# Splitting the last FFN residual and the last output store into per-row-tile steps, with new signals from the tensor engine through the vector engine to the store queue

A Trainium2 kernel in raw Bass, reviewed for correctness before it was run.

## The reference

~~~python
import numpy as np
import jax
import jax.numpy as jnp
def _softmax(x, axis=-1):
    return jax.nn.softmax(x, axis=axis)
def _gelu(x):
    return jax.nn.gelu(x, approximate=True)
def _silu(x):
    return jax.nn.silu(x)
def _sigmoid(x):
    return jax.nn.sigmoid(x)
def _layernorm(x, axis=-1, eps=1e-05):
    m = jnp.mean(x, axis=axis, keepdims=True)
    v = jnp.var(x, axis=axis, keepdims=True)
    return (x - m) / jnp.sqrt(v + eps)
def _scatter_add(tgt, idx, src, axis=0):
    return tgt.at[idx].add(src)
def _segment_sum(src, seg, n):
    return jax.ops.segment_sum(src, seg, n)
kernel_name = 'mk_macaron_d1_jaxref_r8_60d043'
def setup_inputs(seed: int=0):
    np.random.seed(seed)
    _w = jnp.asarray
    def _L0_attn_setup():
        import jax, jax.numpy as jnp
        import numpy as np
        B, N, DIM = (2, 256, 256)
        HEADS, DIM_HEAD, GQA = (16, 64, 4)
        KV_HEADS = HEADS // GQA
        DIM_INNER = HEADS * DIM_HEAD
        KV_INNER = KV_HEADS * DIM_HEAD
        THETA = 10000.0
        def _rotate_half(t):
            t1, t2 = jnp.split(t, 2, axis=-1)
            return jnp.concatenate([-t2, t1], axis=-1)
        key = jax.random.key(seed)
        k1, k2, k3 = jax.random.split(key, 3)
        x = jax.random.normal(k1, (B, N, DIM), dtype=jnp.float32)
        gamma = jnp.ones((DIM,), dtype=jnp.float32)
        w_qkv = jax.random.normal(k2, (DIM, DIM_INNER + 2 * KV_INNER), dtype=jnp.float32) * DIM ** (-0.5)
        w_out = jax.random.normal(k3, (DIM_INNER, DIM), dtype=jnp.float32) * DIM_INNER ** (-0.5)
        return {'x': x, 'gamma': gamma, 'w_qkv': w_qkv, 'w_out': w_out}
    _L0_attn_in = _L0_attn_setup()
    def _L0_ffn_setup():
        import jax, jax.numpy as jnp
        import numpy as np
        DIM_IN = 256
        DIM_HIDDEN = 1024
        key = jax.random.key(seed)
        k_x, k_g, k_u, k_d = jax.random.split(key, 4)
        s_in = 1.0 / np.sqrt(DIM_IN)
        s_hid = 1.0 / np.sqrt(DIM_HIDDEN)
        x = jax.random.normal(k_x, (4, 256, DIM_IN), dtype=jnp.float32)
        w_gate = jax.random.uniform(k_g, (DIM_HIDDEN, DIM_IN), jnp.float32, -s_in, s_in)
        w_up = jax.random.uniform(k_u, (DIM_HIDDEN, DIM_IN), jnp.float32, -s_in, s_in)
        w_down = jax.random.uniform(k_d, (DIM_IN, DIM_HIDDEN), jnp.float32, -s_hid, s_hid)
        return {'x': x, 'w_gate': w_gate, 'w_up': w_up, 'w_down': w_down}
    _L0_ffn_in = _L0_ffn_setup()
    _d = {'L0_attn_x': _L0_attn_in['x'], 'L0_attn_gamma': _L0_attn_in['gamma'], 'L0_attn_w_qkv': _L0_attn_in['w_qkv'], 'L0_attn_w_out': _L0_attn_in['w_out'], 'L0_ffn_w_gate': _L0_ffn_in['w_gate'], 'L0_ffn_w_up': _L0_ffn_in['w_up'], 'L0_ffn_w_down': _L0_ffn_in['w_down']}
    _x0 = _d['L0_attn_x']
    _d['L0_attn_x'] = jax.random.normal(jax.random.fold_in(jax.random.key(seed), 1), (8, 256, 256), dtype=_x0.dtype)
    del _x0
    return _d
def reference(L0_attn_x, L0_attn_gamma, L0_attn_w_qkv, L0_attn_w_out, L0_ffn_w_gate, L0_ffn_w_up, L0_ffn_w_down):
    def _L0_attn_ref(x, gamma, w_qkv, w_out):
        import jax, jax.numpy as jnp
        import numpy as np
        B, N, DIM = (2, 256, 256)
        HEADS, DIM_HEAD, GQA = (16, 64, 4)
        KV_HEADS = HEADS // GQA
        DIM_INNER = HEADS * DIM_HEAD
        KV_INNER = KV_HEADS * DIM_HEAD
        THETA = 10000.0
        def _rotate_half(t):
            t1, t2 = jnp.split(t, 2, axis=-1)
            return jnp.concatenate([-t2, t1], axis=-1)
        b, n, _ = x.shape
        norm = jnp.linalg.norm(x, axis=-1, keepdims=True)
        x_n = x / jnp.maximum(norm, 1e-12) * DIM ** 0.5 * gamma
        qkv = (x_n @ w_qkv).reshape(b, n, HEADS + 2 * KV_HEADS, DIM_HEAD)
        q = qkv[..., :HEADS, :]
        k = qkv[..., HEADS:HEADS + KV_HEADS, :]
        v = qkv[..., HEADS + KV_HEADS:, :]
        pos = jnp.arange(n, dtype=jnp.float32)
        inv_freq = THETA ** (-(jnp.arange(0, DIM_HEAD, 2, dtype=jnp.float32) / DIM_HEAD))
        freqs = pos[:, None] * inv_freq[None, :]
        rot = jnp.concatenate([freqs, freqs], axis=-1)[:, None, :]
        cos, sin = (jnp.cos(rot), jnp.sin(rot))
        q = q * cos + _rotate_half(q) * sin
        k = k * cos + _rotate_half(k) * sin
        k = jnp.tile(k, (1, 1, GQA, 1))
        v = jnp.tile(v, (1, 1, GQA, 1))
        q = q * DIM_HEAD ** (-0.5)
        sim = jnp.einsum('bihd,bjhd->bhij', q, k)
        causal_mask = jnp.triu(jnp.ones((n, n), dtype=bool), 1)
        sim = jnp.where(causal_mask, -jnp.finfo(sim.dtype).max, sim)
        attn = jax.nn.softmax(sim, axis=-1)
        out = jnp.einsum('bhij,bjhd->bihd', attn, v)
        out = out.reshape(b, n, DIM_INNER)
        return out @ w_out
    def _L0_ffn_ref(x, w_gate, w_up, w_down):
        import jax, jax.numpy as jnp
        import numpy as np
        DIM_IN = 256
        DIM_HIDDEN = 1024
        gate = jnp.einsum('bsd,hd->bsh', x, w_gate)
        up = jnp.einsum('bsd,hd->bsh', x, w_up)
        gated = jax.nn.silu(gate) * up
        return jnp.einsum('bsh,dh->bsd', gated, w_down)
    x = L0_attn_x
    x = x + 0.5 * _L0_ffn_ref(_layernorm(x, axis=-1), L0_ffn_w_gate, L0_ffn_w_up, L0_ffn_w_down)
    x = x + _L0_attn_ref(_layernorm(x, axis=-1), L0_attn_gamma, L0_attn_w_qkv, L0_attn_w_out)
    x = x + 0.5 * _L0_ffn_ref(_layernorm(x, axis=-1), L0_ffn_w_gate, L0_ffn_w_up, L0_ffn_w_down)
    return x
_drawn_inputs = setup_inputs
def setup_inputs(seed=0):
    import zlib
    import numpy as np
    out = dict(_drawn_inputs(seed))
    spreads = {'L0_attn_gamma': (1.0, 0.2)}
    factors = {}
    for name, (base, spread) in spreads.items():
        noise = np.random.default_rng([zlib.crc32(name.encode()), seed]).standard_normal(out[name].shape)
        drawn = base * np.exp(spread * noise) if base else spread * noise
        out[name] = jnp.asarray(drawn.astype(out[name].dtype))
    for name, factor in factors.items():
        out[name] = (out[name] * factor).astype(out[name].dtype)
    return out
~~~

## The kernel before

This version passed the check below.

Parts that the change does not touch are left out, as marked.

~~~python
import numpy as np
import concourse.bass as bass
from concourse import mybir
from contextlib import ExitStack
F32 = mybir.dt.float32
F32R = mybir.dt.float32r
ALU = mybir.AluOpType
ACT = mybir.ActivationFunctionType
BATCH, SEQ, DIM = 8, 256, 256
HEADS, KV_HEADS, DH = 16, 4, 64
GROUP = HEADS // KV_HEADS
HID = 1024
P = 128
NT = SEQ // P
KC = DIM // P
QKV = (HEADS + 2 * KV_HEADS) * DH
PAIRS = HID // (2 * P)
OC = HEADS * DH // P
MASKED = -3.0e38
EPS = 1e-5
NORM_MIN = 1e-12
GROUPS = NT * KV_HEADS
def key_blocks(n):
    return n // KV_HEADS + 1
TRANSPOSES = dict(opening=22, turn=21, ending=20)
# ... lines 26 to 44 left out
JOBS = dict(T=TRANSPOSES["turn"], Q=6, S=GROUPS, V=GROUPS, OT=GROUPS // 2, Y=NT, F=2 * PAIRS, D=2, LN=3, X=1)
def build(nc, x, w_gate, w_up, w_down, w_qkv, w_out, gamma, rope, mask, eye, out):
    ctx = ExitStack()
    with ctx:
        def sb(name, shape, dt=F32):
            return ctx.enter_context(nc.sbuf_tensor(name, shape, dt))
        raised = {}
        def sig(name, per_turn=0):
            semaphore = ctx.enter_context(nc.semaphore(name))
# ... lines 54 to 56 left out
        up_w = [sb(f"up_{s}", [P, KC, HID], F32R) for s in ("hi", "lo")]
        down_w = [sb(f"down_{s}", [P, HID // P, DIM], F32R) for s in ("hi", "lo")]
        qkv_w = [sb(f"qkv_{s}", [P, KC, QKV], F32R) for s in ("hi", "lo")]
        out_w = [sb(f"out_{s}", [P, OC, DIM], F32R) for s in ("hi", "lo")]
        gamma_sb = sb("gamma_sb", [P, KC])
        rope_sb = sb("rope_sb", [P, NT, 2, DH])
        mask_sb = sb("mask_sb", [P, SEQ])
        eye_sb = sb("eye_sb", [P, P])
        exponent = sb("exponent", [P, 2, NT])
        x_in = sb("x_in", [P, NT, DIM])
        x1_next = sb("x1_next", [P, NT, DIM])
        x1 = sb("x1", [P, NT, DIM])
        x2 = sb("x2", [P, NT, DIM])
        y_out = sb("y_out", [P, NT, DIM])
        xn = sb("xn", [P, NT, DIM])
        xf_t = [sb(f"xf_t_{s}", [P, KC, SEQ], F32R) for s in ("hi", "lo")]
        xa_t = [sb(f"xa_t_{s}", [P, KC, SEQ], F32R) for s in ("hi", "lo")]
# ... lines 74 to 90 left out
        with nc.sbuf_tensor("rope_c", [P, 2, 8, DH], F32) as rope_c:
            with nc.sbuf_tensor("rope_s", [P, 2, 8, DH], F32) as rope_s:
# ... lines 93 to 98 left out
        bank = [ctx.enter_context(nc.psum_tensor(f"bank{i}", [P, 512], F32)) for i in range(8)]
        Q_BANKS, S_BANKS, Y_BANKS, T_BANKS = (0, 1, 4), (0, 1), (0, 1), (2, 3)
        O_BANK, G_BANK, U_BANK, D_BANK = 4, 5, 6, 7
        def t_bank(c):
            return bank[T_BANKS[(c["T"] - c["T0"]) % 2]]
        eye_in, gamma_in, rope_in = sig("eye_in"), sig("gamma_in"), sig("rope_in")
        w_in = [sig(f"w_in{i}") for i in range(4)]
        w_hi, w_lo, w_lo_pool = sig("w_hi"), sig("w_lo"), sig("w_lo_pool")
        exponents_set, zeros_set = sig("exponents_set"), sig("zeros_set")
        x0_loaded, x_loaded = sig("x0_loaded"), sig("x_loaded", 16)
        x_sent = sig("x_sent", 16)
        x1_kept = sig("x1_kept", 1)
        ln_var = sig("ln_var", JOBS["LN"])
        ln_pow = sig("ln_pow", JOBS["LN"])
        xn_ready = sig("xn_ready", JOBS["LN"])
        t_ready, t_hi, t_lo = (sig(n, JOBS["T"]) for n in ("t_ready", "t_hi", "t_lo"))
        q_ready = sig("q_ready", 6)
        rope_mul, rope_sum = sig("rope_mul", 6), sig("rope_sum", 6)
        v_done = sig("v_done", NT)
        s_ready, s_used = sig("s_ready", 2 * GROUPS), sig("s_used", 2 * GROUPS)
        low_copied, low_masked = (sig(n, 2 * KV_HEADS) for n in ("low_copied", "low_masked"))
        e_done, r_done, p_done = (sig(n, GROUPS) for n in ("e_done", "r_done", "p_done"))
        o_ready, o_small, o_sum = (sig(n, JOBS["V"]) for n in ("o_ready", "o_small", "o_sum"))
        o_hi, o_lo = (sig(n, JOBS["OT"]) for n in ("o_hi", "o_lo"))
        y_ready, y_used = sig("y_ready", NT), sig("y_used", NT)
        g_ready, u_ready, th_done, gate_used, mul_done, h_hi, h_lo, dn_done = (
            sig(n, JOBS["F"]) for n in
            ("g_ready", "u_ready", "th_done", "gate_used", "mul_done", "h_hi", "h_lo", "dn_done"))
        d_used = sig("d_used", JOBS["D"])
        DVE_OWN = 3 * 2 + 4 + NT
        dve_own = sig("dve_own", DVE_OWN)
        def piece(w, dst, part, k=None):
            return w[part], [d[part] for d in dst], k
        every, width = slice(None), QKV // 2
        halves = [slice(0, HID // 2), slice(HID // 2, HID)]
        chunk_halves = [slice(0, HID // P // 2), slice(HID // P // 2, HID // P)]
        pieces = [piece(w, dst, (every, every, h)) for h in halves for w, dst in ((w_gate, gate_w), (w_up, up_w))]
        pieces += [piece(w_down, down_w, (every, h, every)) for h in chunk_halves]
        pieces += [piece(w_qkv, qkv_w, (every, slice(k, k + 1), slice(i, i + width)), k)
                   for k in range(KC) for i in (0, width)]
        pieces += [piece(w_out, out_w, (every, h, every)) for h in chunk_halves]
        W_GATE_UP, W_QKV, W_ALL = 4, 6 + 2 * KC, len(pieces)
        ON_POOL = [i for i in range(W_GATE_UP, W_ALL) if pieces[i][2] is None]
        def lo_done(i):
            before = sum(j <= i for j in ON_POOL)
            return (w_lo_pool, before) if i in ON_POOL else (w_lo, i + 1 - before)
        def stage(i):
            _, a, n = pieces[i][0].shape
            return probs[:, i % 4].rearrange("p g k -> p (g k)")[:, 0:a * n].rearrange("p (a n) -> p a n", a=a)
        block = ctx.enter_context(nc.Block())
        @block.sync
        def _(sp):
            turn = Turn(raised)
            def rows(array, m):
                return array[bass.ds(m, 1)].rearrange("o (t p) d -> p (o t) d", p=P)
            sp.dma_start(x2[:], rows(x, 0)).then_inc(x0_loaded, 16)
            for i, (src, _, _) in enumerate(pieces):
                if i >= 4:
                    sp.wait_ge(*lo_done(i - 4))
                sp.dma_start(stage(i), src).then_inc(w_in[i % 4], 16)
                if i == 0:
                    sp.dma_start(eye_sb[:], eye).then_inc(eye_in, 16)
                    sp.dma_start(gamma_sb[:], gamma).then_inc(gamma_in, 16)
                if i == W_GATE_UP - 1:
                    sp.dma_start(x_in[:], rows(x, 1)).then_inc(x_loaded, 16)
                if i == W_QKV - 1:
                    sp.dma_start(rope_sb[:], rope).then_inc(rope_in, 16)
                    sp.dma_start(mask_sb[:], mask).then_inc(x_sent, 16)
            sp.wait_ge(d_used, turn.at(d_used, 2))
            sp.dma_start(x_in[:], rows(x, 2)).then_inc(x_loaded, 16)
            with sp.Fori(1, BATCH - 2) as turn.now:
                sp.wait_ge(d_used, turn.at(d_used, 3))
                sp.dma_start(x_in[:], rows(x, turn.now + 2)).then_inc(x_loaded, 16)
                sp.wait_ge(d_used, turn.at(d_used, 4))
                sp.dma_start(rows(out, turn.now - 1), y_out[:]).then_inc(x_sent, 16)
            turn.now = None
            used = 2 + 2 * (BATCH - 3)
            for m, more in ((BATCH - 3, 2), (BATCH - 2, 3), (BATCH - 1, 4)):
                sp.wait_ge(d_used, turn.at(d_used, used + more))
                sp.dma_start(rows(out, m), y_out[:]).then_inc(x_sent, 16)
            sp.wait_ge(x_sent, turn.at(x_sent, 16 + 16 * BATCH))
        @block.gpsimd
        def _(pool):
            turn, per_turn = Turn(raised), dict(T=JOBS["T"], Q=JOBS["Q"], S=JOBS["S"], F=JOBS["F"], LN=JOBS["LN"],
                                                OT=JOBS["OT"], LM=2 * KV_HEADS)
            c = tally(**per_turn, T0=0)
            nc.gpsimd.memset(exponent[:, 0], -0.5).then_inc(exponents_set, 1)
            nc.gpsimd.memset(exponent[:, 1], 0.5).then_inc(exponents_set, 1)
            pool.wait_ge(exponents_set, turn.at(exponents_set, 2))
            def split_lo(i):
                pool.wait_ge(w_hi, turn.at(w_hi, i + 1))
                _, dst, _ = pieces[i]
                nc.gpsimd.tensor_tensor(dst[1], stage(i), dst[0].bitcast(F32), ALU.subtract).then_inc(w_lo_pool, 1)
            def powers():
                pool.wait_ge(ln_var, turn.at(ln_var, c["LN"] + 1))
                nc.gpsimd.tensor_tensor(power_out[:], power_in[:], exponent[:], ALU.pow
                                        ).then_inc(ln_pow, 1)
                c["LN"] += 1
            def rope_add(part, t, i):
                slot = c["Q"] % 2
                pool.wait_ge(rope_mul, turn.at(rope_mul, c["Q"] + 1))
                pool.wait_ge(t_ready, turn.at(t_ready, c["T0"] + (TILE0_DONE[part][i] if t else 0)))
                if i < 2:
                    nc.gpsimd.tensor_tensor(
                        q_rot[:, i], rope_c[:, slot].rearrange("p h d -> p (h d)"),
                        rope_s[:, slot].rearrange("p h d -> p (h d)"), ALU.add).then_inc(rope_sum, 1)
                else:
                    for copy in range(2):
                        last = nc.gpsimd.tensor_tensor(
                            k_rot[:, :, copy, :], rope_c[:, slot, 0:KV_HEADS],
                            rope_s[:, slot, 0:KV_HEADS], ALU.add)
                    last.then_inc(rope_sum, 1)
                c["Q"] += 1
            def low_mask():
                n, pair = c["LM"] // 2 % KV_HEADS, c["LM"] % 2
                pool.wait_ge(low_copied, turn.at(low_copied, c["LM"] + 1))
                part = probs[:, n, 2 * pair:2 * pair + 2, 0:P]
                nc.gpsimd.tensor_tensor(part, part, mask_sb[:, SEQ - P:].unsqueeze(1).broadcast_to([P, 2, P]), ALU.add
                                        ).then_inc(low_masked, 1)
                c["LM"] += 1
            def normalise():
# ... lines 220 to 222 left out
                nc.gpsimd.tensor_tensor(
                    part, part, inv_sum[:, slot].unsqueeze(2).broadcast_to([P, GROUP, keys]),
                    ALU.mult).then_inc(p_done, 1)
                c["S"] += 1
            def hidden_lo():
                slot = c["F"] % 2
                pool.wait_ge(h_hi, turn.at(h_hi, c["F"] + 1))
                pool.wait_ge(dn_done, turn.at(dn_done, c["F"] - 1))
                nc.gpsimd.tensor_tensor(
                    hid_lo[:, slot].rearrange("p c n -> p (c n)"), hid[:, slot],
# ... lines 233 to 246 left out
            rope_add("opening", 0, 2), hidden_lo(), rope_add("opening", 1, 0), rope_add("opening", 1, 1)
            pool.wait_ge(x_sent, turn.at(x_sent, 16))
            low_mask(), low_mask(), rope_add("opening", 1, 2), low_mask(), low_mask(), normalise(), low_mask()
            low_mask(), low_mask(), low_mask(), normalise(), hidden_lo(), normalise(), normalise(), normalise()
# ... lines 251 to 253 left out
            before = dict(c)
            with pool.Fori(1, BATCH - 1) as turn.now:
                c["T0"] = c["T"]
                powers(), rope_add("turn", 0, 0), rope_add("turn", 0, 1), rope_add("turn", 0, 2), powers()
# ... lines 258 to 263 left out
            turn.now = None
            after_loop(c, before, per_turn, BATCH - 2)
            c["T0"] = c["T"]
            powers(), rope_add("ending", 0, 0), rope_add("ending", 0, 1), rope_add("ending", 0, 2)
# ... lines 268 to 273 left out
        def _(act):
            turn, per_turn = Turn(raised), dict(T=JOBS["T"], S=JOBS["S"], V=JOBS["V"], OT=JOBS["OT"], F=JOBS["F"],
                                                H=JOBS["F"], Y=JOBS["Y"], D=JOBS["D"], LC=2 * KV_HEADS)
# ... lines 277 to 329 left out
            def small_half(n):
# ... lines 331 to 334 left out
                rows, other = slice(DH * odd, DH * odd + DH), slice(DH - DH * odd, 2 * DH - DH * odd)
                nc.scalar.activation(o_sums[rows], bank[O_BANK][other], ACT.Copy).then_inc(o_small, 1)
                c["V"] += 1
            def outputs_hi():
# ... lines 339 to 350 left out
            def hidden_hi():
                slot = c["H"] % 2
                act.wait_ge(mul_done, turn.at(mul_done, c["H"] + 1))
                act.wait_ge(dn_done, turn.at(dn_done, c["H"] - 1))
                nc.scalar.activation(hid_hi[:, slot].rearrange("p c n -> p (c n)"), hid[:, slot], ACT.Copy
                                     ).then_inc(h_hi, 1)
# ... lines 357 to 395 left out
        def _(dve):
            turn, per_turn = Turn(raised), dict(T=JOBS["T"], Q=JOBS["Q"], S=JOBS["S"], R=JOBS["S"], V=JOBS["V"],
                                         Y=JOBS["Y"], F=JOBS["F"], D=JOBS["D"], LN=JOBS["LN"], X=1, A=1, W=1,
# ... lines 399 to 404 left out
            def split_lo(i):
# ... lines 406 to 408 left out
                nc.vector.scalar_tensor_tensor(out=dst[1], in0=stage(i), scalar=scale, in1=dst[0].bitcast(F32),
                                               op0=ALU.mult, op1=ALU.subtract).then_inc(w_lo, 1)
            def statistics(src):
                for t in range(NT):
                    last = nc.vector.bn_stats(stats[:, t], src[:, t])
# ... lines 414 to 422 left out
                nc.vector.tensor_scalar(power_in[:, 0], mean_var[:, :, 1], EPS, None, ALU.add)
                nc.vector.tensor_copy(power_in[:, 1], mean_var[:, :, 1]).then_inc(ln_var, 1)
            def first_statistics():
                dve.wait_ge(x_loaded, turn.at(x_loaded, 16 * (c["X"] + 1)))
                statistics(x_in)
                c["X"] += 1
            def attention_statistics():
                dve.wait_ge(d_used, turn.at(d_used, c["D"]))
                statistics(x1_next)
            def second_statistics(src):
                dve.wait_ge(y_used, turn.at(y_used, c["Y"]))
                statistics(src)
            def normal_rows(src, unit=False):
                dve.wait_ge(ln_pow, turn.at(ln_pow, c["LN"] + 1))
                dve.wait_ge(t_ready, turn.at(t_ready, c["T"]))
                rstd = power_out[:, 0]
                if unit:
# ... lines 440 to 444 left out
                    settle(nc.vector.scalar_tensor_tensor(
                        out=factor[:], in0=factor[:], scalar=float(DIM) ** 0.5, in1=rstd,
                        op0=ALU.mult, op1=ALU.mult))
                    rstd = factor[:]
                for t in range(NT):
                    last = nc.vector.tensor_scalar(xn[:, t], src[:, t], mean_var[:, t, 0:1], rstd[:, t:t + 1],
                                                   ALU.subtract, ALU.mult)
                last.then_inc(xn_ready, 1)
                c["LN"] += 1
            def lo(dst, src, hi):
                dve.wait_ge(t_hi, turn.at(t_hi, c["T"] + 1))
                nc.vector.tensor_tensor(dst, src, hi.bitcast(F32), ALU.subtract).then_inc(t_lo, 1)
                c["T"] += 1
            def x_lo(dst):
                lo(dst[1][:].rearrange("p k s -> p (k s)"), t_bank(c)[:], dst[0][:].rearrange("p k s -> p (k s)"))
            def q_lo(t, i):
                dve.wait_ge(t_hi, turn.at(t_hi, c["T"] + 1))
                src = t_bank(c)[:].rearrange("p (a s) -> p a s", a=4)
                for odd in range(2):
                    rows, other = slice(DH * odd, DH * odd + DH), slice(DH - DH * odd, 2 * DH - DH * odd)
                    heads = slice(8 * i + odd, 8 * i + 8, 2)
                    last = nc.vector.tensor_tensor(q_t[other, t, heads, :], src[rows],
                                                   q_t[rows, t, heads, :].bitcast(F32), ALU.subtract)
                last.then_inc(t_lo, 1)
                c["T"] += 1
# ... lines 470 to 475 left out
            def rope_products(t, i):
                slot, b = c["Q"] % 2, bank[Q_BANKS[i]]
                heads, half = (8 if i < 2 else KV_HEADS), DH // 2
                src = b[:, 0:heads * DH].rearrange("p (h d) -> p h d", h=heads)
                dve.wait_ge(q_ready, turn.at(q_ready, c["Q"] + 1))
                dve.wait_ge(rope_sum, turn.at(rope_sum, c["Q"] - 1))
                nc.vector.tensor_tensor(rope_c[:, slot, 0:heads], src,
                                        rope_sb[:, t, 0].unsqueeze(1).broadcast_to([P, heads, DH]), ALU.mult)
                for s in range(2):
                    to, of = slice(half * s, half * s + half), slice(half - half * s, DH - half * s)
                    last = nc.vector.tensor_tensor(rope_s[:, slot, 0:heads, to], src[:, :, of],
                                                   rope_sb[:, t, 1, to].unsqueeze(1).broadcast_to([P, heads, half]),
                                                   ALU.mult)
                last.then_inc(rope_mul, 1)
                c["Q"] += 1
                if i == 2:
                    vals = b[:, KV_HEADS * DH:2 * KV_HEADS * DH].rearrange("p (a e d) -> p a e d", a=2, e=2)
                    pair = v_halves[:, t].rearrange("p (a e) (s d) -> p a (e s) d", a=2, s=2)
                    settle(nc.vector.tensor_copy(pair[:, :, 0:4:3], vals))
                    nc.vector.tensor_tensor(pair[:, :, 1:3], vals, pair[:, :, 0:4:3].bitcast(F32), ALU.subtract
                                            ).then_inc(v_done, 1)
            def mask_max(pair):
# ... lines 498 to 506 left out
                for g in range(2 * pair, 2 * pair + 2):
                    part = probs[:, slot, g, 0:keys]
                    last = nc.vector.tensor_tensor_reduce(
                        part, bank[S_BANKS[pair]][:, g % 2 * SEQ:g % 2 * SEQ + keys],
                        mask_sb[:, SEQ - keys:SEQ] if second_tile else part, -DH ** -0.5, 3.4e38, ALU.add, ALU.min,
                        neg_max[:, slot, g:g + 1])
                last.then_inc(s_used, 1)
                c["S"] += pair
            def inverse():
                slot = c["R"] % 4
                dve.wait_ge(e_done, turn.at(e_done, c["R"] + 1))
                nc.vector.reciprocal(inv_sum[:, slot], row_sum[:, slot]).then_inc(r_done, 1)
                c["R"] += 1
            def add_large_half(n):
                rows = slice(DH * (n % 2), DH * (n % 2) + DH)
                dve.wait_ge(o_small, turn.at(o_small, c["V"] + 1))
                nc.vector.tensor_tensor(o_sums[rows], o_sums[rows], bank[O_BANK][rows], ALU.add).then_inc(o_sum, 1)
                c["V"] += 1
            def attention_residual(dst, t):
                dve.wait_ge(y_ready, turn.at(y_ready, c["Y"] + 1))
                dve.wait_ge(x1_kept, turn.at(x1_kept, c["Y"] // NT + 1))
                dve.wait_ge(d_used, turn.at(d_used, c["D"]))
                nc.vector.tensor_tensor(dst[:, t], bank[Y_BANKS[t]][:, 0:DIM], x1[:, t], ALU.add
                                        ).then_inc(y_used, 1)
                c["Y"] += 1
            def gate_product():
                slot = c["F"] % 2
                dve.wait_ge(th_done, turn.at(th_done, c["F"] + 1))
                nc.vector.scalar_tensor_tensor(out=hid[:, slot], in0=hid[:, slot], scalar=1.0, in1=bank[G_BANK][:],
                                               op0=ALU.add, op1=ALU.mult).then_inc(gate_used, 1)
            def up_product():
                slot = c["F"] % 2
                dve.wait_ge(u_ready, turn.at(u_ready, c["F"] + 1))
                dve.wait_ge(gate_used, turn.at(gate_used, c["F"] + 1))
                nc.vector.tensor_tensor(hid[:, slot], hid[:, slot], bank[U_BANK][:], ALU.mult
                                        ).then_inc(mul_done, 1)
                c["F"] += 1
            def ffn_residual(dst, src):
                dve.wait_ge(dn_done, turn.at(dn_done, PAIRS * (c["D"] + 1)))
                if dst is x1_next:
                    dve.wait_ge(x1_kept, turn.at(x1_kept, c["A"]))
                    c["A"] += 1
                else:
                    dve.wait_ge(x_sent, turn.at(x_sent, 16 + 16 * c["W"]))
                    c["W"] += 1
                nc.vector.scalar_tensor_tensor(
                    out=dst[:].rearrange("p t d -> p (t d)"), in0=bank[D_BANK][:], scalar=0.25,
                    in1=src[:].rearrange("p t d -> p (t d)"), op0=ALU.mult, op1=ALU.add
                ).then_inc(d_used, 1)
                c["D"] += 1
            nc.vector.memset(o_sums[:], 0.0).then_inc(zeros_set, 1)
            c["T0"] = -1
            dve.wait_ge(x0_loaded, turn.at(x0_loaded, 16))
            statistics(x2), normal_rows(x2), split_lo(0), x_lo(xf_t), split_lo(1), first_statistics()
            gate_product(), up_product(), split_lo(2), gate_product(), split_lo(3), up_product(), split_lo(6)
            gate_product(), up_product(), split_lo(7), gate_product(), up_product(), normal_rows(x_in), split_lo(8)
            x_lo(xf_t), split_lo(9), ffn_residual(x1_next, x2), attention_statistics(), gate_product(), up_product()
            normal_rows(x1_next, True), x_lo(xa_t), gate_product(), up_product()
            dve.wait_ge(rope_in, turn.at(rope_in, 16))
            rope_products(0, 0), rope_products(0, 1), rope_products(0, 2), rope_products(1, 0), q_lo(0, 0)
            rope_products(1, 1), q_lo(0, 1), k_lo(0), gate_product(), rope_products(1, 2), mask_max(0), mask_max(1)
            q_lo(1, 1), up_product(), mask_max(0), inverse(), mask_max(1), q_lo(1, 0), mask_max(0), mask_max(1)
            k_lo(1), p_lo(0, 0), inverse(), mask_max(0), mask_max(1), inverse(), mask_max(0), mask_max(1)
            add_large_half(0), p_lo(1, 0), mask_max(0), inverse(), mask_max(1), inverse(), add_large_half(1)
            p_lo(2, 0), mask_max(0), mask_max(1), gate_product(), inverse(), mask_max(0), p_lo(3, 0), up_product()
            inverse(), add_large_half(2), p_lo(4, 1), p_lo(4, 0), add_large_half(3), mask_max(1), p_lo(5, 1)
            p_lo(5, 0), inverse(), add_large_half(4), p_lo(6, 1), p_lo(6, 0), ffn_residual(x1_next, x_in)
            add_large_half(5), p_lo(7, 0), attention_statistics(), p_lo(7, 1), add_large_half(6)
            normal_rows(x1_next, True), attention_residual(x2, 0), add_large_half(7), x_lo(xa_t)
            attention_residual(x2, 1)
            before = dict(c)
            with dve.Fori(1, BATCH - 1) as turn.now:
                c["T0"] = c["T"]
                first_statistics(), rope_products(0, 0), rope_products(0, 1), normal_rows(x_in), rope_products(0, 2)
                x_lo(xf_t), rope_products(1, 0), q_lo(0, 0), gate_product(), second_statistics(x2), up_product()
                k_lo(0), q_lo(0, 1), gate_product(), rope_products(1, 1), up_product(), mask_max(0)
                rope_products(1, 2), mask_max(1), gate_product(), up_product(), mask_max(0), normal_rows(x2)
                q_lo(1, 0), mask_max(1), mask_max(0), q_lo(1, 1), inverse(), gate_product(), mask_max(1), inverse()
                x_lo(xf_t), up_product(), mask_max(0), k_lo(1), mask_max(1), inverse(), gate_product(), p_lo(0, 0)
                mask_max(0), inverse(), mask_max(1), p_lo(1, 0), add_large_half(0), mask_max(0), up_product()
                inverse(), mask_max(1), add_large_half(1), p_lo(2, 0), mask_max(0), p_lo(3, 0), gate_product()
                mask_max(1), up_product(), inverse(), add_large_half(2), mask_max(0), p_lo(4, 1), p_lo(4, 0)
                inverse(), ffn_residual(x1_next, x_in), add_large_half(3), mask_max(1), gate_product(), p_lo(5, 1)
                p_lo(5, 0), up_product(), add_large_half(4), inverse(), p_lo(6, 1), gate_product(), p_lo(6, 0)
                add_large_half(5), up_product(), attention_statistics(), p_lo(7, 1), p_lo(7, 0), add_large_half(6)
                normal_rows(x1_next, True), add_large_half(7), x_lo(xa_t), ffn_residual(y_out, x2)
                attention_residual(x2, 0), attention_residual(x2, 1)
            turn.now = None
            after_loop(c, before, per_turn, BATCH - 2)
            c["T0"] = c["T"]
            second_statistics(x2), rope_products(0, 0), rope_products(0, 1), normal_rows(x2), rope_products(0, 2)
            q_lo(0, 0), q_lo(0, 1), rope_products(1, 0), k_lo(0), rope_products(1, 1), x_lo(xf_t), mask_max(0)
            mask_max(1), rope_products(1, 2), mask_max(0), mask_max(1), q_lo(1, 0), inverse(), q_lo(1, 1)
            mask_max(0), inverse(), k_lo(1), mask_max(1), gate_product(), p_lo(0, 0), up_product(), mask_max(0)
            inverse(), mask_max(1), p_lo(1, 0), add_large_half(0), mask_max(0), mask_max(1), inverse(), mask_max(0)
            gate_product(), add_large_half(1), mask_max(1), inverse(), mask_max(0), p_lo(2, 0), mask_max(1)
            p_lo(3, 0), inverse(), mask_max(0), add_large_half(2), mask_max(1), inverse(), p_lo(4, 0)
            add_large_half(3), p_lo(4, 1), up_product(), p_lo(5, 1), inverse(), p_lo(5, 0), add_large_half(4)
            gate_product(), p_lo(6, 1), add_large_half(5), p_lo(6, 0), up_product(), p_lo(7, 1), p_lo(7, 0)
            add_large_half(6), add_large_half(7), attention_residual(x_in, 0), gate_product()
            attention_residual(x_in, 1), second_statistics(x_in), up_product(), normal_rows(x_in), x_lo(xf_t)
            gate_product(), up_product(), ffn_residual(y_out, x2), gate_product(), up_product(), gate_product()
            up_product(), gate_product(), up_product(), ffn_residual(y_out, x_in)
        @block.tensor
        def _(pe):
            turn, per_turn = Turn(raised), dict(T=JOBS["T"], Q=JOBS["Q"], S=JOBS["S"], O=JOBS["V"], Y=JOBS["Y"],
                                        F=JOBS["F"], DN=JOBS["F"], D=JOBS["D"], LN=JOBS["LN"], V=NT,
                                        last0=JOBS["T"], last1=JOBS["T"])
            c = tally(**per_turn, T0=0, P0=0, Q0=0, O0=0, qk0=0, qk1=0, ff=0, xa=0, p0=0, p1=0)
            def product(dst, a, b, start, stop, shared=False):
                for i, (x, y) in enumerate(((0, 0), (0, 1), (1, 0))):
                    last = nc.tensor.matmul(dst, a[x], b[y], start=start and i == 0, stop=stop and i == 2,
                                            skip_group_check=shared)
                return last
            def transposes(blocks):
                last_use = f"last{(c['T'] - c['T0']) % 2}"
                pe.wait_ge(t_lo, turn.at(t_lo, c[last_use]))
                for i, block_in in enumerate(blocks):
                    last = nc.tensor.transpose(t_bank(c)[:, i * P:i * P + P], block_in, eye_sb[:])
                last.then_inc(t_ready, 1)
                c["T"] += 1
                c[last_use] = c["T"]
            def x_transposes(use):
                pe.wait_ge(xn_ready, turn.at(xn_ready, c["LN"] + 1))
# ... lines 631 to 641 left out
            def qkv(t, i):
# ... lines 643 to 648 left out
                elif t == 1:
                    pe.wait_ge(v_done, turn.at(v_done, c["V"]))
                rows = slice(t * P, t * P + P)
                for k in range(KC):
                    last = product(bank[Q_BANKS[i]][:], [x[:, k, rows] for x in xa_t],
                                   [w[:, k, 512 * i:512 * i + 512] for w in qkv_w], k == 0, k == KC - 1)
                last.then_inc(q_ready, 1)
                c["Q"] += 1
                c["V"] += i == 2
            def scores(pair):
# ... lines 659 to 665 left out
                for g in range(2 * pair, 2 * pair + 2):
                    dst = bank[S_BANKS[pair]][:, g % 2 * SEQ:g % 2 * SEQ + SEQ]
                    if t == 0:
                        last = nc.tensor.matmul(dst, q_t[:, t, KV_HEADS * g + j, :], k_t[:, j, :, 0:P],
# ... lines 670 to 682 left out
            def values(n):
# ... lines 684 to 689 left out
                for kb in range(t + 1):
                    for s in range(2):
                        last = nc.tensor.matmul(bank[O_BANK][:], v_halves[:, kb, j], p_t[n % 2][s][:, kb],
                                                start=kb == 0 and s == 0, stop=kb == t and s == 1)
                last.then_inc(o_ready, 1)
                c["O"] += 1
            def projection(t, jp):
# ... lines 697 to 699 left out
                for k in range(jp, OC, 2):
                    last = product(bank[Y_BANKS[t]][:, 0:DIM], [o[:, t, jp, k // 2] for o in o_t],
                                   [w[:, k] for w in out_w], k == 0, k == OC - 1)
                if jp:
                    last.then_inc(y_ready, 1)
                    c["Y"] += 1
            def hidden_product(weight, b):
                for h in range(2):
                    cols = slice((2 * (c["F"] % PAIRS) + h) * P, (2 * (c["F"] % PAIRS) + h + 1) * P)
                    for k in range(KC):
                        last = product(bank[b][:, h * SEQ:h * SEQ + SEQ], [w[:, k, cols] for w in weight],
                                       [x[:, k] for x in xf_t], k == 0, k == KC - 1)
                return last
            def gate():
                pe.wait_ge(t_lo, turn.at(t_lo, c["ff"]))
                pe.wait_ge(gate_used, turn.at(gate_used, c["F"]))
                hidden_product(gate_w, G_BANK).then_inc(g_ready, 1)
            def up():
                pe.wait_ge(mul_done, turn.at(mul_done, c["F"]))
                hidden_product(up_w, U_BANK).then_inc(u_ready, 1)
                c["F"] += 1
            def down():
                p, slot = c["DN"] % PAIRS, c["DN"] % 2
                pe.wait_ge(h_lo, turn.at(h_lo, c["DN"] + 1))
                if p == 0:
                    pe.wait_ge(d_used, turn.at(d_used, c["D"]))
                for t in range(NT):
                    for h in range(2):
                        last = product(bank[D_BANK][:, t * DIM:t * DIM + DIM],
                                       [x[:, slot, h, t * P:t * P + P] for x in (hid_hi, hid_lo)],
                                       [w[:, 2 * p + h] for w in down_w],
                                       p == 0 and t == 0 and h == 0, p == PAIRS - 1 and t == NT - 1 and h == 1,
                                       shared=True)
                last.then_inc(dn_done, 1)
                c["DN"] += 1
                if p == PAIRS - 1:
                    c["D"] += 1
            pe.wait_ge(zeros_set, turn.at(zeros_set, 1))
            for _ in range(3):
                nc.tensor.matmul(bank[G_BANK][:], o_sums[:, 0:P], o_sums[:], start=True, stop=True)
            c["T0"] = -1
            pe.wait_ge(eye_in, turn.at(eye_in, 16))
            x_transposes("ff")
            pe.wait_ge(w_lo, turn.at(w_lo, 1))
            gate()
            pe.wait_ge(w_lo, turn.at(w_lo, 2))
            up(), gate(), up()
            pe.wait_ge(w_lo, turn.at(w_lo, 3))
            gate()
            pe.wait_ge(w_lo_pool, turn.at(w_lo_pool, 1))
            down()
            pe.wait_ge(w_lo, turn.at(w_lo, 4))
            up(), gate(), up(), down(), x_transposes("ff")
            pe.wait_ge(w_lo_pool, turn.at(w_lo_pool, 2))
            down(), down(), gate(), up(), gate(), x_transposes("xa"), up()
# ... lines 755 to 766 left out
            before = dict(c)
            with pe.Fori(1, BATCH - 1) as turn.now:
                c["T0"], c["P0"], c["Q0"], c["O0"], c["xa"] = c["T"], c["S"], c["Q"], c["O"], c["T"]
                qkv(0, 0), qkv(0, 1), qkv(0, 2), qkv(1, 0), x_transposes("ff"), q_transposes("turn", 0, 0)
# ... lines 771 to 780 left out
            turn.now = None
            after_loop(c, before, per_turn, BATCH - 2)
            c["T0"], c["P0"], c["Q0"], c["O0"], c["xa"] = c["T"], c["S"], c["Q"], c["O"], c["T"]
            qkv(0, 0), qkv(0, 1), qkv(0, 2), q_transposes("ending", 0, 0), q_transposes("ending", 0, 1), qkv(1, 0)
# ... lines 785 to 794 left out
_INS = ["x", "w_gate", "w_up", "w_down", "w_qkv", "w_out", "gamma", "rope", "mask", "eye"]
# ... lines 796 to 803 left out
def kernel(L0_attn_x, L0_attn_gamma, L0_attn_w_qkv, L0_attn_w_out, L0_ffn_w_gate, L0_ffn_w_up, L0_ffn_w_down):
# ... lines 805 to 820 left out
    args = [nc.dram_tensor(f"in_{n}", given[n].shape, F32, kind="ExternalInput").ap() for n in _INS]
    out = nc.dram_tensor("out_0", (BATCH, SEQ, DIM), F32, kind="ExternalOutput").ap()
# ... lines 823 to 826 left out
~~~

## The change

The change shortens the tail of the kernel. In the final down projection of the last batch element, the tensor engine signals after each 128-row tile instead of once at the end. The vector engine can then form the residual of the first tile while the second is still being multiplied, and its store starts early. Two new semaphores, `tile_done` and `tile_out`, carry the two hand-offs, and the final wait on `x_sent` is raised for the additional store.

~~~diff
--- before.py
+++ after.py
@@ -124,8 +124,9 @@
         g_ready, u_ready, th_done, gate_used, mul_done, h_hi, h_lo, dn_done = (
             sig(n, JOBS["F"]) for n in
             ("g_ready", "u_ready", "th_done", "gate_used", "mul_done", "h_hi", "h_lo", "dn_done"))
         d_used = sig("d_used", JOBS["D"])
+        tile_done, tile_out = sig("tile_done"), sig("tile_out")
         DVE_OWN = 3 * 2 + 4 + NT
         dve_own = sig("dve_own", DVE_OWN)
         def piece(w, dst, part, k=None):
             return w[part], [d[part] for d in dst], k
@@ -172,12 +173,15 @@
                 sp.wait_ge(d_used, turn.at(d_used, 4))
                 sp.dma_start(rows(out, turn.now - 1), y_out[:]).then_inc(x_sent, 16)
             turn.now = None
             used = 2 + 2 * (BATCH - 3)
-            for m, more in ((BATCH - 3, 2), (BATCH - 2, 3), (BATCH - 1, 4)):
+            for m, more in ((BATCH - 3, 2), (BATCH - 2, 3)):
                 sp.wait_ge(d_used, turn.at(d_used, used + more))
                 sp.dma_start(rows(out, m), y_out[:]).then_inc(x_sent, 16)
-            sp.wait_ge(x_sent, turn.at(x_sent, 16 + 16 * BATCH))
+            for t in range(NT):
+                sp.wait_ge(tile_out, turn.at(tile_out, t + 1))
+                sp.dma_start(rows(out, BATCH - 1)[:, t], y_out[:, t]).then_inc(x_sent, 16)
+            sp.wait_ge(x_sent, turn.at(x_sent, 16 + 16 * (BATCH + 1)))
         @block.gpsimd
         def _(pool):
             turn, per_turn = Turn(raised), dict(T=JOBS["T"], Q=JOBS["Q"], S=JOBS["S"], F=JOBS["F"], LN=JOBS["LN"],
                                                 OT=JOBS["OT"], LM=2 * KV_HEADS)
@@ -553,8 +557,15 @@
                     out=dst[:].rearrange("p t d -> p (t d)"), in0=bank[D_BANK][:], scalar=0.25,
                     in1=src[:].rearrange("p t d -> p (t d)"), op0=ALU.mult, op1=ALU.add
                 ).then_inc(d_used, 1)
                 c["D"] += 1
+            def last_residual(src, t):
+                dve.wait_ge(tile_done, turn.at(tile_done, t + 1))
+                if t == 0:
+                    dve.wait_ge(x_sent, turn.at(x_sent, 16 + 16 * c["W"]))
+                nc.vector.scalar_tensor_tensor(
+                    out=y_out[:, t], in0=bank[D_BANK][:, t * DIM:t * DIM + DIM], scalar=0.25, in1=src[:, t],
+                    op0=ALU.mult, op1=ALU.add).then_inc(tile_out, 1)
             nc.vector.memset(o_sums[:], 0.0).then_inc(zeros_set, 1)
             c["T0"] = -1
             dve.wait_ge(x0_loaded, turn.at(x0_loaded, 16))
             statistics(x2), normal_rows(x2), split_lo(0), x_lo(xf_t), split_lo(1), first_statistics()
@@ -605,9 +616,9 @@
             gate_product(), p_lo(6, 1), add_large_half(5), p_lo(6, 0), up_product(), p_lo(7, 1), p_lo(7, 0)
             add_large_half(6), add_large_half(7), attention_residual(x_in, 0), gate_product()
             attention_residual(x_in, 1), second_statistics(x_in), up_product(), normal_rows(x_in), x_lo(xf_t)
             gate_product(), up_product(), ffn_residual(y_out, x2), gate_product(), up_product(), gate_product()
-            up_product(), gate_product(), up_product(), ffn_residual(y_out, x_in)
+            up_product(), gate_product(), up_product(), last_residual(x_in, 0), last_residual(x_in, 1)
         @block.tensor
         def _(pe):
             turn, per_turn = Turn(raised), dict(T=JOBS["T"], Q=JOBS["Q"], S=JOBS["S"], O=JOBS["V"], Y=JOBS["Y"],
                                         F=JOBS["F"], DN=JOBS["F"], D=JOBS["D"], LN=JOBS["LN"], V=NT,
@@ -729,9 +740,12 @@
                                        [x[:, slot, h, t * P:t * P + P] for x in (hid_hi, hid_lo)],
                                        [w[:, 2 * p + h] for w in down_w],
                                        p == 0 and t == 0 and h == 0, p == PAIRS - 1 and t == NT - 1 and h == 1,
                                        shared=True)
-                last.then_inc(dn_done, 1)
+                    if c["DN"] == BATCH * JOBS["F"] - 1:
+                        last.then_inc(tile_done, 1)
+                if c["DN"] < BATCH * JOBS["F"] - 1:
+                    last.then_inc(dn_done, 1)
                 c["DN"] += 1
                 if p == PAIRS - 1:
                     c["D"] += 1
             pe.wait_ge(zeros_set, turn.at(zeros_set, 1))
~~~

## The check

The check is the build for the chip, then a run in the instruction-level simulator with its race detector on. The run must end, and the outputs must be finite and agree with the reference within bounds. The ways it can end:

A. it passes
B. a data race: two accesses to the same memory (SBUF, PSUM or DRAM) that nothing orders, a PSUM bank conflict among them
C. a semaphore race: a wait that different increments can meet, or an increment or clear that is not ordered with a wait and can change what the wait sees
D. deadlock or hang: instructions wait on each other for ever, whether the build finds the cycle, the simulator stops, or the run times out
E. NaN or inf turns up in an output or on the way
F. wrong values: finite, but they differ from the reference by more than the check allows
G. a read of memory that was never written or still holds another tile's data, or an access out of bounds
H. the build refuses the kernel: no space, an operand or instruction that the hardware rules do not allow, or a check of the builder such as low-precision accumulation
I. the chip stops the program with an error

## The review, before the run

**PSUM bank of the down projection (highest risk).** Both row tiles live in one bank, `bank[D_BANK]`, which is bank 7: tile 0 in columns 0–255, tile 1 in columns 256–511. Before, `ffn_residual` waited for `dn_done`, raised by the last matmul of both tiles, so the tensor engine had finished with the bank.

Now the last `down()` raises `tile_done` inside `for t in range(NT)`. After the first increment the tensor engine goes straight on to tile 1: two `h` values times three terms of `product`, so six matmuls of 256 columns into bank 7. No wait stands between the tiles.

On the other side, `dve.wait_ge(tile_done, turn.at(tile_done, t + 1))` lets `last_residual(x_in, 0)` read `bank[D_BANK][:, 0:256]` once the count is 1. Nothing orders that read against the six writes.

The bytes are disjoint, but the bank and all four quadrants are the same. The Trainium skill's PSUM page says that such a pair collides even on disjoint columns, and that hardware does not arbitrate. The windows do overlap: six matmuls take at least 6 × 256 / 2.4 GHz = 640 ns, and the vector read takes about (120 + 256) / 0.96 GHz = 390 ns, starting as the second tile starts. The opposite pairing is safe: tile 1 is read after count 2, when no matmul remains.

Attention output tiles use separate banks, `bank[Y_BANKS[t]]`, with a signal per tile. The down projection has no such separation.

**Accumulation flags.** `start` is set only on the first matmul of pair 0, and tile 1's first write finds clear bits and overwrites. Tile 0 is complete at `tile_done` = 1, because its earlier pairs ran in program order. `stop` comes only on tile 1, so tile 0 is read before the group is marked closed. `skip_group_check` covers the group check, and a synchronised read is legal in itself.

**Which `down()` is special.** PAIRS is 4 and `JOBS["F"]` is 8, so `BATCH * JOBS["F"] - 1` is 63. The opening gives 8, the six loop trips 48 and the ending 8, so DN reaches 63 only at the final call. The loop body is traced with small counts and never matches.

**`dn_done` stops at 63.** The only visible wait for 64 was in the removed `ffn_residual(y_out, x_in)`. `hidden_hi` and `hidden_lo` wait for at most 62. Safe.

**`d_used` stops at 15.** The opening gives 2, the loop 12 and the ending 1. The store queue now waits for 14 and 15, and the last pair-0 `down()` waits for 15. Safe.

**`x_sent`.** The mask gives 16 and outputs 0–6 give 112, so 128. `c["W"]` is 7 at `last_residual`, so its wait is 16 + 112 = 128, which means output 6 has left `y_out` before it is overwritten. The two tile stores add 32. The final wait, 16 + 16 × 9 = 160, is the total, so it passes only when both stores have landed, although they share a semaphore.

**`tile_done`, `tile_out`.** Each has one producer, two increments in order, and waits for 1 and 2 outside any loop. No cycle arises: the tensor engine never waits on them, and the 128 on `x_sent` that `last_residual` waits for comes from DMAs that the store queue issues before its first `tile_out` wait.

**`y_out`, `x_in`.** The store of `y_out[:, 0]` and the write of `y_out[:, 1]` are disjoint. `x_in` was completed earlier, behind the `y_used` wait in `second_statistics`.

**Shapes and numerics.** `rows(out, BATCH - 1)[:, t]` and `y_out[:, t]` are both [128, 256]. The residual has one PSUM and one SBUF tensor input, and the arithmetic per element is unchanged.

**Least trust:** the vector read of tile 0 in bank 7 beside the tensor engine's writes of tile 1. The doubt left is whether the detector judges PSUM by bank or by byte.

A 0.25, B 0.64, C 0.03, D 0.02, E 0.01, F 0.01, G 0.01, H 0.02, I 0.01

Forecast: B.

## The result

The version failed with a data race.

~~~text
PsumBankConflict: PSUM bank conflict (core 0): DVE READ(bank7) and the earlier PE WRITE(bank7) both use PSUM bank 7, partitions 0-31, and nothing orders them: the earlier instruction is PE instruction #4227 and engine DVE is only synchronized with PE instructions through #4221. Two engines may not access one 2048-byte PSUM bank within the same 32-partition quadrant at the same time, reads included and whether or not their bytes overlap (here partitions 0-127 on PE and 0-127 on DVE): the bank is one single-ported RAM per partition and the hardware does not arbitrate. On trn2 the NEFF runs to completion and NRT reports TRAINIUM_NC_ERROR_TYPE_PSUM_COLLISION (NRT_EXEC_COMPLETED_WITH_ERR, code 1004), a colliding read can return corrupted data and a colliding Activation or DVE write is mostly dropped; measured for every pairing of a PE write, an Activation read or write and a DVE read or write in one block, clean across quadrants and across banks. Order the two with a semaphore wait, or put them on different banks. (neuron-cc's scheduler fences such pairs, in a pass concourse does not run; Tile serializes the accesses to each PSUM bank.)
Prior Instruction I-4338 :  PE Matmult out=[dt.float32@bank7_set+256:[[512, 128], [1, 256]]] in=[dt.float32r@down_hi_set+1792:[[2048, 128], [1, 256]], dt.float32r@hid_lo_set+896:[[1024, 128], [1, 128]]] start_tensor_calc=False stop_tensor_calc=True tile_size=(128, 128) tile_position=(0, 0)  update:S[tile_done]++1
Current Instruction I-2177 : DVE TensorScalarPtr wait:S[x_sent]>=128 out=[dt.float32@y_out_set:[[512, 128], [1, 256]]] in=[dt.float32@bank7_set:[[512, 128], [1, 256]], 0.25, dt.float32@x_in_set:[[512, 128], [1, 256]]] op0=AluOpType.mult reverse0=False op1=AluOpType.add reverse1=False apply_transpose=False is_tensor_scalar_addr=False is_scalar_tensor_tensor=True is_tensor_tensor_scan=False negate_second_output=False  update:S[tile_out]++1
~~~

## The repair

A later version passed the same check. Against the failing version:

~~~diff
--- before.py
+++ after.py
@@ -92,19 +92,19 @@
             with nc.sbuf_tensor("rope_s", [P, 2, 8, DH], F32) as rope_s:
                 pass
         p_odd = [sb(f"p_odd_{s}", [P, NT, GROUP * P], F32R) for s in ("hi", "lo")]
         p_even = [sb(f"p_even_{s}", [P, NT, GROUP * P], F32R) for s in ("hi", "lo")]
         p_t = [p_even, p_odd]
         o_sums = sb("o_sums", [P, GROUP * P])
         o_t = [sb(f"o_t_{s}", [P, NT, 2, GROUP, P], F32R) for s in ("hi", "lo")]
         bank = [ctx.enter_context(nc.psum_tensor(f"bank{i}", [P, 512], F32)) for i in range(8)]
         Q_BANKS, S_BANKS, Y_BANKS, T_BANKS = (0, 1, 4), (0, 1), (0, 1), (2, 3)
-        O_BANK, G_BANK, U_BANK, D_BANK = 4, 5, 6, 7
+        O_BANK, G_BANK, U_BANK, D_BANK, LAST_BANK = 4, 5, 6, 7, 0
         def t_bank(c):
             return bank[T_BANKS[(c["T"] - c["T0"]) % 2]]
         eye_in, gamma_in, rope_in = sig("eye_in"), sig("gamma_in"), sig("rope_in")
         w_in = [sig(f"w_in{i}") for i in range(4)]
         w_hi, w_lo, w_lo_pool = sig("w_hi"), sig("w_lo"), sig("w_lo_pool")
         exponents_set, zeros_set = sig("exponents_set"), sig("zeros_set")
         x0_loaded, x_loaded = sig("x0_loaded"), sig("x_loaded", 16)
         x_sent = sig("x_sent", 16)
         x1_kept = sig("x1_kept", 1)
@@ -557,19 +557,19 @@
                     out=dst[:].rearrange("p t d -> p (t d)"), in0=bank[D_BANK][:], scalar=0.25,
                     in1=src[:].rearrange("p t d -> p (t d)"), op0=ALU.mult, op1=ALU.add
                 ).then_inc(d_used, 1)
                 c["D"] += 1
             def last_residual(src, t):
                 dve.wait_ge(tile_done, turn.at(tile_done, t + 1))
                 if t == 0:
                     dve.wait_ge(x_sent, turn.at(x_sent, 16 + 16 * c["W"]))
                 nc.vector.scalar_tensor_tensor(
-                    out=y_out[:, t], in0=bank[D_BANK][:, t * DIM:t * DIM + DIM], scalar=0.25, in1=src[:, t],
+                    out=y_out[:, t], in0=bank[LAST_BANK if t else D_BANK][:, t * DIM:t * DIM + DIM], scalar=0.25, in1=src[:, t],
                     op0=ALU.mult, op1=ALU.add).then_inc(tile_out, 1)
             nc.vector.memset(o_sums[:], 0.0).then_inc(zeros_set, 1)
             c["T0"] = -1
             dve.wait_ge(x0_loaded, turn.at(x0_loaded, 16))
             statistics(x2), normal_rows(x2), split_lo(0), x_lo(xf_t), split_lo(1), first_statistics()
             gate_product(), up_product(), split_lo(2), gate_product(), split_lo(3), up_product(), split_lo(6)
             gate_product(), up_product(), split_lo(7), gate_product(), up_product(), normal_rows(x_in), split_lo(8)
             x_lo(xf_t), split_lo(9), ffn_residual(x1_next, x2), attention_statistics(), gate_product(), up_product()
             normal_rows(x1_next, True), x_lo(xa_t), gate_product(), up_product()
@@ -726,27 +726,30 @@
                 pe.wait_ge(gate_used, turn.at(gate_used, c["F"]))
                 hidden_product(gate_w, G_BANK).then_inc(g_ready, 1)
             def up():
                 pe.wait_ge(mul_done, turn.at(mul_done, c["F"]))
                 hidden_product(up_w, U_BANK).then_inc(u_ready, 1)
                 c["F"] += 1
             def down():
                 p, slot = c["DN"] % PAIRS, c["DN"] % 2
                 pe.wait_ge(h_lo, turn.at(h_lo, c["DN"] + 1))
+                ends = c["DN"] // PAIRS == 2 * BATCH - 1
                 if p == 0:
                     pe.wait_ge(d_used, turn.at(d_used, c["D"]))
+                if p == 0 and ends:
+                    pe.wait_ge(y_used, turn.at(y_used, c["Y"]))
                 for t in range(NT):
                     for h in range(2):
-                        last = product(bank[D_BANK][:, t * DIM:t * DIM + DIM],
+                        first, final = p == 0 and h == 0, p == PAIRS - 1 and h == 1
+                        last = product(bank[LAST_BANK if ends and t else D_BANK][:, t * DIM:t * DIM + DIM],
                                        [x[:, slot, h, t * P:t * P + P] for x in (hid_hi, hid_lo)],
                                        [w[:, 2 * p + h] for w in down_w],
-                                       p == 0 and t == 0 and h == 0, p == PAIRS - 1 and t == NT - 1 and h == 1,
-                                       shared=True)
+                                       first and (ends or t == 0), final and (ends or t == NT - 1), shared=True)
                     if c["DN"] == BATCH * JOBS["F"] - 1:
                         last.then_inc(tile_done, 1)
                 if c["DN"] < BATCH * JOBS["F"] - 1:
                     last.then_inc(dn_done, 1)
                 c["DN"] += 1
                 if p == PAIRS - 1:
                     c["D"] += 1
             pe.wait_ge(zeros_set, turn.at(zeros_set, 1))
             for _ in range(3):
~~~

## Which parts matter

Each of these was run through the same check:

- only the part of the repair at lines 101 to 101 (from `O_BANK, G_BANK, U_BANK, D_BANK = 4, 5, 6, 7`) of the failing version: failed with a data race, as before
- the repair without its part at lines 566 to 566 (from `out=y_out[:, t], in0=bank[D_BANK][:, t * DIM:t * DIM + DIM], scalar=0.`) of the failing version: passed the check
- the repair without its part at lines 735 to 743 (from `if p == 0:`) of the failing version: failed with a data race, as before

## Why

The last `down()` now signals per row tile. `last.then_inc(tile_done, 1)` stands inside `for t in range(NT)`, yet both tiles still go to `bank[D_BANK]`, bank 7: tile 0 in columns 0–255, tile 1 in columns 256–511.

The order of events follows from that:

1. The tensor engine finishes tile 0 and raises `tile_done` to 1.
2. It goes on without a wait to tile 1: two values of `h` times three terms of `product`, so six matmuls into bank 7.
3. `last_residual(x_in, 0)` waits for `tile_done` at 1 and then reads columns 0–255 of bank 7. Nothing orders this read against the six matmuls.

The message fits to the instruction. DVE is synchronised with PE through #4221 and the conflicting write is #4227, six later. That write goes to `bank7_set+256`. It takes `down_hi` at 1792 = 7 × 256, which is chunk 7 (p = 3, h = 1), and `hid_lo` at 896 = 512 + 256 + 128, which is slot 1, h = 1, t = 1. It carries `update:S[tile_done]++1`, so it is the last matmul of tile 1. The DVE instruction reads `bank7_set` from offset 0 and writes `y_out_set` from offset 0, so it is tile 0's residual. The bytes are disjoint; the rule is per bank and quadrant.

The repair's part in `down()` removes the race. For the last group (`ends`, DN 60 to 63) tile 1 goes to `bank[LAST_BANK]`, bank 0. The read of tile 0 in bank 7 then stands beside writes to bank 0, and the read of tile 1 comes after `tile_done` at 2. This is a cure, and tile 0's residual may still run beside tile 1's matmuls.

The same part gives each tile its own `start` and `stop`, as each is now alone in its bank. It also adds a `y_used` wait, so that bank 0 is free of the attention residual's reads. Neither was tried apart from the bank choice, so the runs do not show whether each was needed.

The partial runs agree. The constant `LAST_BANK` alone changes nothing. Without the part in `down()` the race stays, because both tiles are still written to bank 7. Without the change to the read in `last_residual` the check passes.

That last pass needs care. In that variant tile 1 is computed in bank 0, but DVE still reads columns 256–511 of bank 7. The code last wrote those columns at DN 59, in the FFN of batch element 6; the last group's `start` on tile 0 clears bits, not data. By the code, 128 of the 2048 output rows get another element's FFN term. The line is therefore not part of the race's cure, but the result is wrong without it. The pass suggests that the check's bounds are too wide to see this. The bounds are not shown, so that is a reading of the code and not a measured error.

Not settled: whether read and writes overlapped in simulated time, since the message shows only missing order.

## On a chip

Yes, if the two accesses coincide: the Trainium skill's PSUM page reports that a matmul write beside a VectorE read in one bank and quadrant raises `PSUM_COLLISION`, even on disjoint columns, with a run ending in status 1004, and that colliding readers mostly get wrong data. Whether this kernel's read would fall into the window of the six matmuls on a chip was not run.

## The review in hindsight

The forecast was right, and for the right reason. The deciding step was to compare the tiles by bank instead of by columns: "The bytes are disjoint, but the bank and all four quadrants are the same", with the six matmuls after the first `tile_done` counted out. The tool's #4221 and #4227 differ by the same six.

One flaw is real but did not matter. The review stated "The windows do overlap" with the read "starting as the second tile starts". Tile 0's residual also waits on `x_sent` at 128, and the message prints that wait on the conflicting instruction. The review computed the 128 but did not put that wait into its timing. Overlap in time was thus not established; the missing order was, and that is what the detector reported.

## What to carry to other kernels

When one completion signal is split into several so that a reader can start early, list what the producer still writes after each partial signal, and compare it with the reader by PSUM bank and quadrant, not by columns. If bank and quadrant are shared, the pair needs an order, or separate banks or quadrants. When the later part moves to another bank, check who last used that bank, and that the part's first matmul there starts its own accumulation. When data moves to another bank, change writer and reader together: here a variant that moved only the writer passed the check, although by the code it read another batch element's columns.
